# Distance stage of the alignment: squared context chunks summed before the ones-matmul, a separate point at which distance scratch is free, and reordered prefetch loads

A Trainium2 kernel in raw Bass, reviewed for correctness before it was run.

## The reference

~~~python
import numpy as np
import jax
import jax.numpy as jnp
def _softmax(x, axis=-1):
    return jax.nn.softmax(x, axis=axis)
def _gelu(x):
    return jax.nn.gelu(x, approximate=True)
def _silu(x):
    return jax.nn.silu(x)
def _sigmoid(x):
    return jax.nn.sigmoid(x)
def _layernorm(x, axis=-1, eps=1e-05):
    m = jnp.mean(x, axis=axis, keepdims=True)
    v = jnp.var(x, axis=axis, keepdims=True)
    return (x - m) / jnp.sqrt(v + eps)
def _scatter_add(tgt, idx, src, axis=0):
    return tgt.at[idx].add(src)
def _segment_sum(src, seg, n):
    return jax.ops.segment_sum(src, seg, n)
kernel_name = 'mk_perceiver_d1_seqx_r4_6a655e'
def setup_inputs(seed: int=0):
    np.random.seed(seed)
    _w = jnp.asarray
    def _rec_inputs():
        import jax
        import jax.numpy as jnp
        _rk = jax.random.key(seed)
        x = 6.313e-05 + 0.9998 * jax.random.normal(jax.random.fold_in(_rk, 1), (32, 64, 256), jnp.float32)
        _lenS = 64 - jax.random.randint(jax.random.fold_in(_rk, 7), (32,), 0, max(1, 64 // 4) + 1, jnp.int32)
        _lenS2 = 1601 - jax.random.randint(jax.random.fold_in(_rk, 8), (32,), 0, max(1, 1601 // 4) + 1, jnp.int32)
        _ctx_1024P = jax.random.normal(jax.random.fold_in(_rk, 11), (32, 16, 256), jnp.float32)
        _ctx_1024c = jax.random.dirichlet(jax.random.fold_in(_rk, 511), 0.3 * jnp.ones((16,), jnp.float32), (32, 1601))
        _ctx_1024t = jnp.einsum('bsk,bkd->bsd', _ctx_1024c, _ctx_1024P)
        _ctx_1024t = _ctx_1024t * jax.lax.rsqrt(jnp.mean(jnp.square(_ctx_1024t)) + 1e-12) * 0.953939
        ctx_1024 = -0.000214406 + 1.00034 * (_ctx_1024t + 0.3 * jax.random.normal(jax.random.fold_in(_rk, 611), (32, 1601, 256), jnp.float32))
        return (x, ctx_1024)
    x, ctx_1024 = _rec_inputs()
    def _L0_xattn_setup():
        import jax, jax.numpy as jnp
        import numpy as np
        from jax import lax
        BIG = jnp.float32(1e+30)
        def _pairwise_euclidean(a, b):
            aa = jnp.sum(a * a, axis=-1)[:, None]
            bb = jnp.sum(b * b, axis=-1)[None, :]
            ab = a @ b.T
            return jnp.sqrt(jnp.maximum(aa + bb - 2.0 * ab, 0.0))
        def _dtw_cost(D):
            row0 = jnp.cumsum(D[0])
            def row_step(prev_row, d_row):
                first = d_row[0] + prev_row[0]
                def col_step(left, inp):
                    d_ij, up, diag = inp
                    r = d_ij + jnp.minimum(jnp.minimum(up, left), diag)
                    return (r, r)
                _, rest = lax.scan(col_step, first, (d_row[1:], prev_row[1:], prev_row[:-1]))
                row = jnp.concatenate([first[None], rest])
                return (row, row)
            _, rows = lax.scan(row_step, row0, D[1:])
            return jnp.concatenate([row0[None], rows], axis=0)
        def _backtrack(R, T1, T2):
            L = T1 + T2 - 1
            def step(carry, _):
                i, j, done = carry
                valid = jnp.logical_not(done)
                cd = jnp.where((i > 0) & (j > 0), R[jnp.maximum(i - 1, 0), jnp.maximum(j - 1, 0)], BIG)
                cu = jnp.where(i > 0, R[jnp.maximum(i - 1, 0), j], BIG)
                cl = jnp.where(j > 0, R[i, jnp.maximum(j - 1, 0)], BIG)
                choice = jnp.argmin(jnp.stack([cd, cu, cl]))
                ni = jnp.where(choice <= 1, i - 1, i)
                nj = jnp.where((choice == 0) | (choice == 2), j - 1, j)
                at_origin = (i == 0) & (j == 0)
                ni = jnp.where(at_origin, 0, ni)
                nj = jnp.where(at_origin, 0, nj)
                return ((ni, nj, done | at_origin), (i, j, valid))
            init = (jnp.int32(T1 - 1), jnp.int32(T2 - 1), jnp.bool_(False))
            _, (i_idx, j_idx, valid) = lax.scan(step, init, None, length=L)
            return (i_idx, j_idx, valid)
        def _align_one(small, large):
            T_small, d = small.shape
            T_large = large.shape[0]
            D = _pairwise_euclidean(small, large)
            R = _dtw_cost(D)
            i_idx, j_idx, valid = _backtrack(R, T_small, T_large)
            contrib = small[i_idx] * valid[:, None].astype(small.dtype)
            expanded = jnp.zeros((T_large, d), dtype=small.dtype).at[j_idx].add(contrib)
            return expanded
        key = jax.random.key(seed)
        k1, k2 = jax.random.split(key)
        teacher = jax.random.normal(k1, (16, 100, 256), dtype=jnp.float32)
        student = jax.random.normal(k2, (16, 150, 256), dtype=jnp.float32)
        return {'teacher_features': teacher, 'student_features': student}
    _L0_xattn_all = _L0_xattn_setup()
    _L0_xattn_in = {k: v for k, v in _L0_xattn_all.items() if k in ()}
    del _L0_xattn_all
    def _L0_attn_setup():
        import jax, jax.numpy as jnp
        import numpy as np
        B, T, D, NH = (4, 512, 256, 16)
        HD = D // NH
        def _rwkv7_forward(x, Wr, Wk, Wv, Ww, Wo):
            b, t, d = x.shape
            nh, hd = (NH, d // NH)
            r = jax.nn.sigmoid(x @ Wr.T).reshape(b, t, nh, hd)
            k = (x @ Wk.T).reshape(b, t, nh, hd)
            v = (x @ Wv.T).reshape(b, t, nh, hd)
            w = (jax.nn.sigmoid(x @ Ww.T) * 0.99).reshape(b, t, nh, hd)
            def step(state, inp):
                w_t, k_t, v_t, r_t = inp
                state = state * w_t[..., :, None] + v_t[..., :, None] * k_t[..., None, :]
                out_t = r_t * state.sum(-1)
                return (state, out_t)
            seq = (jnp.moveaxis(w, 1, 0), jnp.moveaxis(k, 1, 0), jnp.moveaxis(v, 1, 0), jnp.moveaxis(r, 1, 0))
            state0 = jnp.zeros((b, nh, hd, hd), dtype=x.dtype)
            _, outs = jax.lax.scan(step, state0, seq)
            out = jnp.moveaxis(outs, 0, 1).reshape(b, t, d)
            eps = jnp.asarray(jnp.finfo(out.dtype).eps, out.dtype)
            out = out * jax.lax.rsqrt(jnp.mean(out * out, axis=-1, keepdims=True) + eps)
            return out @ Wo.T
        key = jax.random.key(seed)
        ks = jax.random.split(key, 6)
        scale = 0.02
        x = jax.random.normal(ks[0], (B, T, D), dtype=jnp.float32)
        Wr = jax.random.normal(ks[1], (D, D), dtype=jnp.float32) * scale
        Wk = jax.random.normal(ks[2], (D, D), dtype=jnp.float32) * scale
        Wv = jax.random.normal(ks[3], (D, D), dtype=jnp.float32) * scale
        Ww = jax.random.normal(ks[4], (D, D), dtype=jnp.float32) * scale
        Wo = jax.random.normal(ks[5], (D, D), dtype=jnp.float32) * scale
        return {'x': x, 'Wr': Wr, 'Wk': Wk, 'Wv': Wv, 'Ww': Ww, 'Wo': Wo}
    _L0_attn_all = _L0_attn_setup()
    _L0_attn_in = {k: v for k, v in _L0_attn_all.items() if k in ('Wr', 'Wk', 'Wv', 'Ww', 'Wo')}
    del _L0_attn_all
    def _L0_ffn_setup():
        import jax, jax.numpy as jnp
        import numpy as np
        DIM = 256
        HIDDEN = 704
        N_EXPERTS = 8
        TOP_K = 2
        B, S = (4, 512)
        def _ffn(x, w1, w2, w3):
            h = jax.nn.silu(x @ w1.T) * (x @ w3.T)
            return h @ w2.T
        key = jax.random.key(seed)
        ks = jax.random.split(key, 9)
        scale = 1.0 / np.sqrt(DIM)
        x = jax.random.normal(ks[0], (B, S, DIM), dtype=jnp.float32)
        gate_w = jax.random.normal(ks[1], (N_EXPERTS, DIM), dtype=jnp.float32) * scale
        w1 = jax.random.normal(ks[2], (N_EXPERTS, HIDDEN, DIM), dtype=jnp.float32) * scale
        w2 = jax.random.normal(ks[3], (N_EXPERTS, DIM, HIDDEN), dtype=jnp.float32) * (1.0 / np.sqrt(HIDDEN))
        w3 = jax.random.normal(ks[4], (N_EXPERTS, HIDDEN, DIM), dtype=jnp.float32) * scale
        sw1 = jax.random.normal(ks[5], (HIDDEN, DIM), dtype=jnp.float32) * scale
        sw2 = jax.random.normal(ks[6], (DIM, HIDDEN), dtype=jnp.float32) * (1.0 / np.sqrt(HIDDEN))
        sw3 = jax.random.normal(ks[7], (HIDDEN, DIM), dtype=jnp.float32) * scale
        return {'x': x, 'gate_w': gate_w, 'w1': w1, 'w2': w2, 'w3': w3, 'sw1': sw1, 'sw2': sw2, 'sw3': sw3}
    _L0_ffn_all = _L0_ffn_setup()
    _L0_ffn_in = {k: v for k, v in _L0_ffn_all.items() if k in ('gate_w', 'w1', 'w2', 'w3', 'sw1', 'sw2', 'sw3')}
    del _L0_ffn_all
    return {'x': x, 'ctx_1024': ctx_1024, 'L0_attn_Wr': _L0_attn_in['Wr'], 'L0_attn_Wk': _L0_attn_in['Wk'], 'L0_attn_Wv': _L0_attn_in['Wv'], 'L0_attn_Ww': _L0_attn_in['Ww'], 'L0_attn_Wo': _L0_attn_in['Wo'], 'L0_ffn_gate_w': _L0_ffn_in['gate_w'], 'L0_ffn_w1': _L0_ffn_in['w1'], 'L0_ffn_w2': _L0_ffn_in['w2'], 'L0_ffn_w3': _L0_ffn_in['w3'], 'L0_ffn_sw1': _L0_ffn_in['sw1'], 'L0_ffn_sw2': _L0_ffn_in['sw2'], 'L0_ffn_sw3': _L0_ffn_in['sw3']}
def reference(x, ctx_1024, L0_attn_Wr, L0_attn_Wk, L0_attn_Wv, L0_attn_Ww, L0_attn_Wo, L0_ffn_gate_w, L0_ffn_w1, L0_ffn_w2, L0_ffn_w3, L0_ffn_sw1, L0_ffn_sw2, L0_ffn_sw3):
    import jax
    import jax.numpy as jnp
    def _L0_xattn_ref(teacher_features, student_features):
        import jax, jax.numpy as jnp
        import numpy as np
        from jax import lax
        BIG = jnp.float32(1e+30)
        def _pairwise_euclidean(a, b):
            aa = jnp.sum(a * a, axis=-1)[:, None]
            bb = jnp.sum(b * b, axis=-1)[None, :]
            ab = a @ b.T
            return jnp.sqrt(jnp.maximum(aa + bb - 2.0 * ab, 0.0))
        def _dtw_cost(D):
            row0 = jnp.cumsum(D[0])
            def row_step(prev_row, d_row):
                first = d_row[0] + prev_row[0]
                def col_step(left, inp):
                    d_ij, up, diag = inp
                    r = d_ij + jnp.minimum(jnp.minimum(up, left), diag)
                    return (r, r)
                _, rest = lax.scan(col_step, first, (d_row[1:], prev_row[1:], prev_row[:-1]))
                row = jnp.concatenate([first[None], rest])
                return (row, row)
            _, rows = lax.scan(row_step, row0, D[1:])
            return jnp.concatenate([row0[None], rows], axis=0)
        def _backtrack(R, T1, T2):
            L = T1 + T2 - 1
            def step(carry, _):
                i, j, done = carry
                valid = jnp.logical_not(done)
                cd = jnp.where((i > 0) & (j > 0), R[jnp.maximum(i - 1, 0), jnp.maximum(j - 1, 0)], BIG)
                cu = jnp.where(i > 0, R[jnp.maximum(i - 1, 0), j], BIG)
                cl = jnp.where(j > 0, R[i, jnp.maximum(j - 1, 0)], BIG)
                choice = jnp.argmin(jnp.stack([cd, cu, cl]))
                ni = jnp.where(choice <= 1, i - 1, i)
                nj = jnp.where((choice == 0) | (choice == 2), j - 1, j)
                at_origin = (i == 0) & (j == 0)
                ni = jnp.where(at_origin, 0, ni)
                nj = jnp.where(at_origin, 0, nj)
                return ((ni, nj, done | at_origin), (i, j, valid))
            init = (jnp.int32(T1 - 1), jnp.int32(T2 - 1), jnp.bool_(False))
            _, (i_idx, j_idx, valid) = lax.scan(step, init, None, length=L)
            return (i_idx, j_idx, valid)
        def _align_one(small, large):
            T_small, d = small.shape
            T_large = large.shape[0]
            D = _pairwise_euclidean(small, large)
            R = _dtw_cost(D)
            i_idx, j_idx, valid = _backtrack(R, T_small, T_large)
            contrib = small[i_idx] * valid[:, None].astype(small.dtype)
            expanded = jnp.zeros((T_large, d), dtype=small.dtype).at[j_idx].add(contrib)
            return expanded
        return jax.vmap(_align_one)(teacher_features, student_features)
    def _L0_attn_ref(x, Wr, Wk, Wv, Ww, Wo):
        import jax, jax.numpy as jnp
        import numpy as np
        B, T, D, NH = (4, 512, 256, 16)
        HD = D // NH
        def _rwkv7_forward(x, Wr, Wk, Wv, Ww, Wo):
            b, t, d = x.shape
            nh, hd = (NH, d // NH)
            r = jax.nn.sigmoid(x @ Wr.T).reshape(b, t, nh, hd)
            k = (x @ Wk.T).reshape(b, t, nh, hd)
            v = (x @ Wv.T).reshape(b, t, nh, hd)
            w = (jax.nn.sigmoid(x @ Ww.T) * 0.99).reshape(b, t, nh, hd)
            def step(state, inp):
                w_t, k_t, v_t, r_t = inp
                state = state * w_t[..., :, None] + v_t[..., :, None] * k_t[..., None, :]
                out_t = r_t * state.sum(-1)
                return (state, out_t)
            seq = (jnp.moveaxis(w, 1, 0), jnp.moveaxis(k, 1, 0), jnp.moveaxis(v, 1, 0), jnp.moveaxis(r, 1, 0))
            state0 = jnp.zeros((b, nh, hd, hd), dtype=x.dtype)
            _, outs = jax.lax.scan(step, state0, seq)
            out = jnp.moveaxis(outs, 0, 1).reshape(b, t, d)
            eps = jnp.asarray(jnp.finfo(out.dtype).eps, out.dtype)
            out = out * jax.lax.rsqrt(jnp.mean(out * out, axis=-1, keepdims=True) + eps)
            return out @ Wo.T
        return _rwkv7_forward(x, Wr, Wk, Wv, Ww, Wo)
    def _L0_ffn_ref(x, gate_w, w1, w2, w3, sw1, sw2, sw3):
        import jax, jax.numpy as jnp
        import numpy as np
        DIM = 256
        HIDDEN = 704
        N_EXPERTS = 8
        TOP_K = 2
        B, S = (4, 512)
        def _ffn(x, w1, w2, w3):
            h = jax.nn.silu(x @ w1.T) * (x @ w3.T)
            return h @ w2.T
        Bx, Sx, D = x.shape
        xf = x.reshape(-1, D)
        logits = xf @ gate_w.T
        scores = jax.nn.softmax(logits, axis=-1)
        topk_scores, topk_idx = jax.lax.top_k(scores, TOP_K)
        topk_scores = topk_scores / (jnp.sum(topk_scores, axis=-1, keepdims=True) + 1e-20)
        y = jnp.zeros_like(xf)
        for e in range(N_EXPERTS):
            we = jnp.sum(jnp.where(topk_idx == e, topk_scores, 0.0), axis=-1)
            y = y + we[:, None] * _ffn(xf, w1[e], w2[e], w3[e])
        y = y.reshape(Bx, Sx, D)
        return y + _ffn(x, sw1, sw2, sw3)
    x = x + _L0_xattn_ref(ctx_1024, _layernorm(x, axis=-1))
    x = x + _L0_attn_ref(_layernorm(x, axis=-1), L0_attn_Wr, L0_attn_Wk, L0_attn_Wv, L0_attn_Ww, L0_attn_Wo)
    x = x + _L0_ffn_ref(_layernorm(x, axis=-1), L0_ffn_gate_w, L0_ffn_w1, L0_ffn_w2, L0_ffn_w3, L0_ffn_sw1, L0_ffn_sw2, L0_ffn_sw3)
    return x
_drawn_inputs = setup_inputs
def setup_inputs(seed=0):
    import zlib
    import numpy as np
    out = dict(_drawn_inputs(seed))
    spreads = {}
    factors = {'L0_attn_Wr': 8.0,
     'L0_attn_Wk': 8.0,
     'L0_attn_Wv': 8.0,
     'L0_attn_Ww': 8.0,
     'L0_attn_Wo': 8.0,
     'L0_ffn_gate_w': 8.0,
     'L0_ffn_w1': 8.0,
     'L0_ffn_w2': 8.0,
     'L0_ffn_w3': 8.0,
     'L0_ffn_sw1': 8.0,
     'L0_ffn_sw2': 8.0,
     'L0_ffn_sw3': 8.0}
    for name, (base, spread) in spreads.items():
        noise = np.random.default_rng([zlib.crc32(name.encode()), seed]).standard_normal(out[name].shape)
        drawn = base * np.exp(spread * noise) if base else spread * noise
        out[name] = jnp.asarray(drawn.astype(out[name].dtype))
    for name, factor in factors.items():
        out[name] = (out[name] * factor).astype(out[name].dtype)
    return out
~~~

## The kernel before

This version passed the check below.

Parts that the change does not touch are left out, as marked.

~~~python
from contextlib import ExitStack
import numpy as np
import concourse.bass as bass
from concourse import mybir
F32 = mybir.dt.float32
BF16 = mybir.dt.bfloat16
I32 = mybir.dt.int32
U32 = mybir.dt.uint32
ALU = mybir.AluOpType
ACT = mybir.ActivationFunctionType
AX = mybir.AxisListType
P = 128
B, T, D = 32, 64, 256
N = 1601
KC = D // P
TILES = B * T // P
SEGS = 8
L = -(-N // SEGS)
GB = P // SEGS
GROUPS = B // GB
STEPS = T + SEGS - 1
SLOTS = STEPS + 1
W = L + 1
BIG = 1e30
QC = 2 * L
QUARTERS = SEGS // 2
HC = 2 * QC
CT = -(-N // P)
CTH = -(-CT // 2)
ROWS_RING = 5
HEADS, HD = 16, 16
CH = 512
CHUNKS = B * T // CH
CTILES = CH // P
E, HID = 8, 704
HH = HID // 2
HC3 = -(-HH // P)
LAST = 4
LEAD = 8
CB = 4
MOE_TILES = 2 * TILES + E - 1
EPS_LN = 1e-5
EPS_RMS = float(np.finfo(np.float32).eps)
TIE = -4e-37
HALF_RSQRT_MAGIC = float(0x5F3759DF - 0x00800000)
# ... lines 46 to 92 left out
def build(nc, x, ctx_nat, ctx_tr, wr_t, wk, wv_t, ww_t, wo_t, gate_t, w1_t, w3_t, w2_t, out):
    stack = ExitStack()
    with stack:
        sem = lambda name: stack.enter_context(nc.semaphore(name))
        psum = [stack.enter_context(nc.psum_tensor(f"bank{i}", [P, 512], F32)) for i in range(8)]
# ... lines 98 to 100 left out
        latents2 = nc.dram_tensor("latents2", (B * T, D), F32).ap()
        sorted_out = nc.dram_tensor("sorted_out", (MOE_TILES * P, D), F32).ap()
# ... lines 103 to 144 left out
        TABLE = SLOTS * W * 4
        PATH = -(-(ROWS_RING * CTH * D + 4 * CT * T + 2 * (T + 1) + 16) * 4 // 32) * 32
        HALF_TILES = 2 * (2 * HH + HC3 * P) * 4
        table_at = [zone(max(TABLE, PATH + HALF_TILES)), zone(TABLE)]
        work_at = cursor[0]
        W_UP, W_DN = 2 * KC * HID * 4, 2 * HC3 * D * 4
# ... lines 151 to 226 left out
        c_ident = pool.do(lambda e: e.affine_select(out=ident[:, :], in_=ident[:, :], compare_op=ALU.not_equal, fill=1.0,
                                                    base=0, pattern=[[-1, P]], channel_multiplier=1), c0)
        c_lane = pool.do(lambda e: e.iota(lane_i[:, :], [[0, 1]], base=0, channel_multiplier=1))
        iota = lambda tile_, pattern, base, step: pool.do(lambda e: e.iota(
            tile_, pattern, base=base, channel_multiplier=step, allow_small_or_imprecise_dtypes=True))
        c_rowP = iota(rowP[:, :], [[P, CT]], 1, 1)
        c_row = iota(row1[:, :], [[1, L]], 1, 0)
        c_step = iota(inject[:, :], [[1, STEPS]], 0, 0)
        c_expert = iota(expert_io[:, :], [[1, E]], 0, 0)
        c_b0 = pool.do(lambda e: e.memset(blocks[:, :], 1.0))
        heads_view = blocks[:, :].rearrange("p (h c) -> p h c", c=HD)
        c_b1 = pool.do(lambda e: e.affine_select(out=heads_view, in_=heads_view, compare_op=ALU.is_ge, fill=0.0, base=0,
                                                 pattern=[[-HD, P // HD], [0, HD]], channel_multiplier=1), c_b0)
        c_blocks = pool.do(lambda e: e.affine_select(out=heads_view, in_=heads_view, compare_op=ALU.is_ge, fill=0.0,
                                                     base=HD - 1, pattern=[[HD, P // HD], [0, HD]],
                                                     channel_multiplier=-1), c_b1)
        c_t0 = pool.do(lambda e: e.memset(before[:, :], 1.0))
        c_before = pool.do(lambda e: e.affine_select(out=before[:, :], in_=before[:, :], compare_op=ALU.is_gt, fill=0.0,
                                                     base=0, pattern=[[1, P]], channel_multiplier=-1), c_t0)
        c_ones = dve.do(lambda e: e.memset(ones[:, :], 1.0))
# ... lines 247 to 252 left out
        t1 = dve.do(lambda e: e.tensor_scalar(shift_rows[:, :], seg[:, :], float(L), None, ALU.mult), c_seg)
        c_row1 = dve.do(lambda e: e.tensor_scalar(row1[:, :], row1[:, :], shift_rows[:, 0:1], None, ALU.add), t1, c_row)
        c_row75 = dve.do(lambda e: e.tensor_scalar(row75[:, :], row1[:, :], -0.25, None, ALU.add), c_row1)
        t2 = dve.do(lambda e: e.tensor_scalar(inject[:, :], inject[:, :], seg[:, 0:1], None, ALU.subtract), c_seg, c_step)
        c_inject = dve.do(lambda e: e.tensor_scalar(inject[:, :], inject[:, :], float(T), float(N), ALU.is_ge, ALU.mult), t2)
        bank_free = [None] * 8
        def layer_norm(src_, dst, n, *ready):
# ... lines 260 to 264 left out
            v, r, a, c, d = mv[:, 0:n, 1], ln_a[:, 0:n], ln_b[:, 0:n], ln_c[:, 0:n], ln_d[:, 0:n]
            k = dve.do(lambda e: e.tensor_scalar(a, v, EPS_LN, None, ALU.add), last)
            k1 = act.do(lambda e: e.activation(r, a, ACT.Sqrt), k)
            yield
            k2 = dve.do(lambda e: e.reciprocal(c, r), k1)
            k3 = dve.do(lambda e: e.tensor_tensor(d, r, r, ALU.mult), k1)
            k4 = dve.do(lambda e: e.tensor_tensor(d, a, d, ALU.subtract), k3)
            k5 = dve.do(lambda e: e.scalar_tensor_tensor(d, d, 0.5, c, ALU.mult, ALU.mult), k4, k2)
            k6 = dve.do(lambda e: e.tensor_tensor(r, r, d, ALU.add), k5)
            k7 = dve.do(lambda e: e.reciprocal(c, r), k6)
            yield
            dve.wait(k7)
            for t in range(n):
                last = dve.do(lambda e: e.tensor_scalar(dst[:, t, :], src_[:, t, :], mv[:, t, 0:1], ln_c[:, t:t + 1],
                                                        ALU.subtract, ALU.mult))
                if t % 2:
                    yield
            return last
        def transpose_pair(src_, t, dst, scale, bank, *ready):
            pe.wait(bank_free[bank], c_ident, *ready)
            for k in range(KC):
                for j in range(2):
                    tick = pe.do(lambda e: e.transpose(psum[bank][:, (2 * k + j) * P:(2 * k + j + 1) * P],
                                                       src_[:, t + j, k * P:(k + 1) * P], ident[:, :]))
            bank_free[bank] = act.do(lambda e: e.activation(dst, psum[bank][:, :].rearrange("p (k n) -> p k n", k=KC),
                                                            ACT.Copy, scale=scale), tick, *ready)
            return bank_free[bank]
        x_tiles = x.rearrange("b t d -> (b t) d").rearrange("(n p) d -> p n d", p=P)
        latents_ready = {}
        lat_got = {}
        def load_latents():
            for c in range(CHUNKS):
                lat_got[c] = Slot(sem(f"lat_in{c}")).dma(sp, lat[:, c * CTILES:(c + 1) * CTILES, :],
                                                         x_tiles[:, c * CTILES:(c + 1) * CTILES, :])
        def latents(c):
            t0 = c * CTILES
            tiles = slice(t0, t0 + CTILES)
            part = latn[c % 2]
            done = yield from layer_norm(lat[:, tiles, :], part, CTILES, lat_got[c], latents_ready.get(t0 - 2 * CTILES))
            for t in range(t0, t0 + CTILES):
                norm_sq = act.do(lambda e: e.activation(lat[:, t, :], part[:, t - t0, :], ACT.Square,
                                                        accum_out=bb[:, t:t + 1]), done)
            for t in range(t0, t0 + CTILES, 2):
                turned = transpose_pair(part, t - t0, latT[:, :, t * P:(t + 2) * P], -2.0, 6 + t // 2 % 2, done)
                latents_ready[t] = latents_ready[t + 1] = turned
            for t in range(t0, t0 + CTILES):
                latents_ready[t] = turned
            yield
        ctxT_in = [Slot(sem(f"ctxT_in{i}")) for i in range(4)]
        ctxT_free, ctxT_got = [[], [], [], []], {}
        LOADS = 2 * TILES
        ctxT_of = lambda n: n % 4 if n < LOADS // GROUPS else n % 2
        dist_out = [Slot(sem(f"dist_out{i}")) for i in range(2)]
        dist_sent = [None, None]
        sq_free, unit_free = [None, None], [None, None]
        table_ready = {}
        def load_ctxT(n):
            i = ctxT_of(n)
            pair, half = divmod(n, 2)
            c0, c1 = half * HC, min(N, (half + 1) * HC)
            for b in range(2):
                ctxT_got[n] = ctxT_in[i].dma(
                    sp, ctxT[i][:, b, :, 0:c1 - c0],
                    ctx_tr[2 * pair + b].rearrange("(k p) i -> p k i", p=P)[:, :, c0:c1], *ctxT_free[i])
        def clear_table(g, *ready):
            tb = table[g]
            pool.do(lambda e: e.memset(tb[:, 0:SEGS, :], BIG), *ready)
            pool.do(lambda e: e.memset(tb[:, T + 1:SLOTS, :], BIG))
            pool.do(lambda e: e.memset(tb[:, SEGS:T + 1, 1 + N - (SEGS - 1) * L:W], BIG))
            return pool.do(lambda e: e.memset(tb[:, SEGS:T + 1, 0:1], BIG))
        def unit_rows(u):
            return min(N, (u % QUARTERS + 1) * QC) - u % QUARTERS * QC
        def squares(u):
            n, q = divmod(u, 2)
            nq, i = unit_rows(u), u % 2
            return act.do(lambda e: e.activation(sq[i][:, :, :, 0:nq], ctxT[ctxT_of(n)][:, :, :, q * QC:q * QC + nq], ACT.Square),
                          ctxT_got[n], sq_free[i])
        def distance_products(u, squared):
            n, half = divmod(u, 2)
            pair, q = divmod(u, QUARTERS)
            nq, i, bank = unit_rows(u), u % 2, u % 3
            ps = psum[bank]
            pe.wait(ctxT_got[n], bank_free[bank], latents_ready[pair], c_ones)
            for k in range(KC):
                for b in range(2):
                    read_ctxT = pe.do(lambda e: e.matmul(
                        ps[b * T:(b + 1) * T, 0:nq], latT[:, k, pair * P + b * T:pair * P + (b + 1) * T],
                        ctxT[ctxT_of(n)][:, b, k, half * QC:half * QC + nq], start=(k == 0), stop=False))
            for k in range(KC):
                for b in range(2):
                    tick = pe.do(lambda e: e.matmul(ps[b * T:(b + 1) * T, 0:nq], ones[:, 0:T], sq[i][:, b, k, 0:nq],
                                                    start=False, stop=(k == KC - 1)), squared)
            sq_free[i] = tick
            if half:
                ctxT_free[ctxT_of(n)] = [read_ctxT, squared]
                following = [m for m in range(n + 1, LOADS) if ctxT_of(m) == ctxT_of(n)]
                if following:
                    load_ctxT(following[0])
            return tick
        def distance_roots(u, product, dve_busy):
            pair, i, nq, bank = u // QUARTERS, u % 2, unit_rows(u), u % 3
            zi, ri = z[i][:, 0:nq], root[i][:, 0:nq]
            if dve_busy:
                z_done = act.do(lambda e: e.activation(zi, psum[bank][:, 0:nq], ACT.Relu, bias=bb[:, pair:pair + 1]),
                                product, unit_free[i])
            else:
                z_done = dve.do(lambda e: e.tensor_scalar(zi, psum[bank][:, 0:nq], bb[:, pair:pair + 1], 0.0, ALU.add,
                                                          ALU.max), product, unit_free[i])
            bank_free[bank] = z_done
            root_done = act.do(lambda e: e.activation(ri, zi, ACT.Sqrt, bias=tiny[:, 0:1]), z_done, unit_free[i], c_tiny)
            sq_done = act.do(lambda e: e.activation(root2[i][:, 0:nq], ri, ACT.Square), root_done)
            return sq_done
        def distance_finish(u, rooted, cleared, dve_busy):
            pair, q = divmod(u, QUARTERS)
            i, nq = u % 2, unit_rows(u)
            zi, ri, di = z[i][:, 0:nq], root[i][:, 0:nq], dist[i][:, 0:nq]
            r2 = root2[i][:, 0:nq]
            err = dve.do(lambda e: e.tensor_tensor(zi, zi, r2, ALU.subtract), rooted)
            slope = dve.do(lambda e: e.tensor_scalar(r2.bitcast(I32), r2.bitcast(I32), -0.5, HALF_RSQRT_MAGIC,
                                                     ALU.mult, ALU.add), err)
            corr = dve.do(lambda e: e.tensor_tensor(zi, zi, r2, ALU.mult), slope)
            done = (pool if dve_busy else dve).do(lambda e: e.tensor_tensor(di, ri, zi, ALU.add), corr, dist_sent[i])
            unit_free[i] = done
            g = pair * 2 // GB
            for s in range(2):
                m = min(L, nq - s * L)
                sg = 2 * q + s
                part = 2 * pair % GB * SEGS + sg
                dist_sent[i] = dist_out[i].dma(
                    sp, table[g][part:part + SEGS + 1:SEGS, 1 + sg:1 + sg + T, 1:1 + m],
                    dist[i][:, s * L:s * L + m], done, cleared)
        def distances(g, cleared, dve_busy):
            per = QUARTERS * TILES // GROUPS
            units = range(g * per, (g + 1) * per)
            squared = squares(units[0])
            rooted = None
            for u in units:
                ready = u + 1 in units and (u + 1) // 2 in ctxT_got
                ahead = squares(u + 1) if ready else None
                product = distance_products(u, squared)
                rooting = distance_roots(u, product, dve_busy)
                if rooted:
                    distance_finish(u - 1, rooted, cleared, dve_busy)
                rooted = rooting
                if u + 1 in units:
                    squared = ahead or squares(u + 1)
                yield
            distance_finish(u, rooted, cleared, dve_busy)
            table_ready[g] = list(dist_sent)
        down = [31] + list(range(31))
        upwards = list(range(1, 32)) + [0]
        shift_free, code_free, min_free = [None], [None, None], [None, None]
        path_ready = {}
        def align(g):
            tb = table[g]
            dve.wait(*table_ready[g], c_first, c_start, c_row1, c_inject, c_nlast)
            pool.wait(*table_ready[g], c_row75)
            def codes(k0, n, ready):
                mins = col_min[k0 // CB % 2][:, 0:n, :]
                left, diag, up = tb[:, k0:k0 + n, 1:W], tb[:, k0:k0 + n, 0:L], tb[:, k0 + 1:k0 + n + 1, 0:L]
                i = k0 // CB % 2
                a, c = above[i][:, 0:n, :], across[i][:, 0:n, :]
                side = pool.do(lambda e: e.tensor_tensor(c, left, diag, ALU.subtract), *ready, code_free[i])
                gain = pool.do(lambda e: e.tensor_tensor(a, up, mins, ALU.subtract))
                min_free[i] = gain
                yield
                sign = act.do(lambda e: e.activation(c, c, ACT.Sign, bias=tiny[:, 0:1]), side, c_tiny)
                half = act.do(lambda e: e.activation(c, c, ACT.Copy, scale=-0.25), sign)
                yield
                yield
                tied = dve.do(lambda e: e.scalar_tensor_tensor(a, c, TIE, a, ALU.mult, ALU.add), half, gain)
                rc = pool.do(lambda e: e.tensor_tensor(c, bc(row75[:, :], n, 1), c, ALU.add), tied)
                yield
                yield
                code_free[i] = dve.do(lambda e: e.scalar_tensor_tensor(left, a, 0.0, c, ALU.is_gt, ALU.mult), rc)
            halo = scan_done = None
            under_way = []
            for step in range(STEPS):
# ... lines 443 to 450 left out
                if step:
                    halo = shift_free[0] = dve.do(lambda e: e.tensor_scalar(cur[:, 0:1], shifted[:, 0:1],
                                                                            first_big[:, 0:1], None, ALU.max), sh)
                first = start[:, 0:1] if step == 0 else cur[:, 0:1]
                scan_done = dve.do(lambda e: e.tensor_tensor_scan(cur[:, 1:W], cm, cur[:, 1:W], first, ALU.min, ALU.add), m, halo)
                if step % CB == CB - 1 or step == STEPS - 1:
                    k0 = step // CB * CB
                    under_way = under_way[-1:] + [codes(k0, step + 1 - k0, [scan_done, halo])]
                    next(under_way[-1])
                yield
            run(under_way[0])
            run(under_way[1])
            th, best = threshold[g], above[0][:, 0, :]
            t_old = dve.do(lambda e: e.memset(th[:, STEPS:SLOTS], float(N)), *code_free)
            for step in range(STEPS - 1, -1, -1):
                code, old, new = tb[:, step, 1:W], th[:, step + 1:step + 2], th[:, step:step + 1]
                a = dve.do(lambda e: e.scalar_tensor_tensor(best, row1[:, :], old, code, ALU.is_le, ALU.mult), t_old)
                s = dve.do(lambda e: e.stream_shuffle(shifted[:, 0:1], old, upwards), shift_free[0], t_old)
                r = dve.do(lambda e: e.tensor_reduce(reach[:, 0:1], best, AX.X, ALU.max), a)
                t_old = dve.do(lambda e: e.scalar_tensor_tensor(new, shifted[:, 0:1], not_last[:, 0:1], reach[:, 0:1],
                                                                ALU.mult, ALU.max), s, r)
                shift_free[0] = t_old
                if step >= T:
                    t_old = dve.do(lambda e: e.tensor_tensor(new, new, inject[:, step:step + 1], ALU.max), t_old)
                yield
            path_ready[g] = t_old
        load_latents()
        for n in range(4):
            load_ctxT(n)
        run(latents(0))
        cleared0 = clear_table(0)
        interleave(distances(0, cleared0, False), (step for c in range(1, CHUNKS) for step in latents(c)), lambda n: 1)
        cleared1 = clear_table(1, *everyone())
        interleave(distances(1, cleared1, True), align(0), lambda n: CB if n * CB < STEPS else CB + 1)
        distances_done = everyone() + [t for t in dist_sent]
        table0_done = Tick(dve.sem, dve.count)
        x_in = Slot(sem("x_in"))
        got_x = x_in.dma(sp, xr[:, :, :], x_tiles, *distances_done)
        rows_in = [Slot(sem(f"rows_in{i}")) for i in range(ROWS_RING)]
        rows_free, rows_got = [table0_done] * ROWS_RING, {}
        path_free, ends_free, cuts_free = [table0_done] * 3, [table0_done], [table0_done] * 2
        added, masked = {}, {}
        def load_rows(n):
            if n >= 2 * B:
                return
            pair, half, b = n // 4, n // 2 % 2, n % 2
            i, t0 = n % ROWS_RING, half * CTH
            r0, r1 = t0 * P, min(N, (t0 + CTH) * P)
            full = (r1 - r0) // P
            source = ctx_nat[2 * pair + b]
            rows_got[n] = rows_in[i].dma(sp, rows_c[i][:, 0:full, :],
                                         source[r0:r0 + full * P, :].rearrange("(t p) d -> p t d", p=P), rows_free[i])
            if r0 + full * P < r1:
                rows_got[n] = rows_in[i].dma(sp, rows_c[i][0:r1 - r0 - full * P, full, :], source[r0 + full * P:r1, :])
        def path_mask(b):
            if b >= B or b // GB not in path_ready or b in masked:
                return
            g, i, row, m = b // GB, b % 2, b % GB * SEGS, b % 3
            tick = pe.do(lambda e: e.matmul(psum[2][:, 0:T + 1], ident[:, row:row + 1].to_broadcast([P, P]),
                                            threshold[g][:, 0:T + 1], start=True, stop=True), bank_free[2], path_ready[g])
            bank_free[2] = cut = act.do(lambda e: e.activation(cuts[i][:, :], psum[2][:, 0:T + 1], ACT.Copy), tick,
                                        cuts_free[i])
            rp, lo, hi = bc(rowP[:, :], T, 2), bc(cuts[i][:, 0:T], CT, 1), bc(cuts[i][:, 1:T + 1], CT, 1)
            dve.do(lambda e: e.tensor_tensor(from_row[:, :, :], rp, lo, ALU.is_ge), cut, ends_free[0], c_rowP)
            h = dve.do(lambda e: e.tensor_tensor(to_row[:, :, :], rp, hi, ALU.is_le))
            cuts_free[i] = h
            masked[b] = ends_free[0] = pool.do(lambda e: e.tensor_tensor(
                on_path[m][:, :, :], from_row[:, :, :], to_row[:, :, :], ALU.mult), h, path_free[m])
        def add_rows(pairs, split=True):
            for pair in pairs:
# ... lines 521 to 524 left out
                for half in range(2):
                    loads = [4 * pair + 2 * half + b for b in range(2)]
                    pe.wait(*(rows_got[n] for n in loads))
                    for t in range(half * CTH, min(CT, (half + 1) * CTH)):
                        k = min(P, N - t * P)
                        for b in range(2):
                            tick = pe.do(lambda e: e.matmul(
                                psum[bank][b * T:(b + 1) * T, 0:D], on_path[(2 * pair + b) % 3][0:k, t, :],
                                rows_c[loads[b] % ROWS_RING][0:k, t - half * CTH, :], start=(t == 0), stop=(t == CT - 1)))
                    for n in loads:
                        rows_free[n % ROWS_RING] = tick
                    for n in loads:
                        load_rows(n + ROWS_RING)
                    if split:
                        yield
                for b in range(2):
                    path_free[(2 * pair + b) % 3] = tick
                bank_free[bank] = added[pair] = dve.do(lambda e: e.tensor_tensor(
                    xr[:, pair, :], xr[:, pair, :], psum[bank][:, 0:D], ALU.add), tick, got_x)
                yield
        rec_in = Slot(sem("rec_in"))
        def load_recurrence():
            for tile_, source in ((w_k, wk), (w_r, wr_t), (w_v, wv_t), (w_w, ww_t), (w_o, wo_t), (w_g, gate_t)):
                got = rec_in.dma(sp, tile_[:, :, :], source.rearrange("(k p) n -> p k n", p=P), *distances_done)
            return got
        def key_weights(got):
            for k in range(KC):
                pe.wait(got, c_blocks, bank_free[3 + k])
                for oc in range(KC):
                    tick = pe.do(lambda e: e.matmul(psum[3 + k][:, oc * P:(oc + 1) * P], w_k[:, oc, k * P:(k + 1) * P],
                                                    blocks[:, :], start=True, stop=True))
                bank_free[3 + k] = act.do(lambda e: e.activation(w_ks[:, k, :], psum[3 + k][:, 0:D], ACT.Copy), tick, got)
            return bank_free[3 + KC - 1]
        latents2_out = Slot(sem("latents2_out"))
        chunk_end = {-1: []}
        h2T_ready, h2T_free = {}, [None, None]
        stored = [None]
        def recurrence(c):
            t0 = c * CTILES
            free = chunk_end[c - 1]
            y_done = yield from layer_norm(xr[:, t0:t0 + CTILES, :], hn, CTILES, *(added[t] for t in range(t0, t0 + CTILES)),
                                *free, stored[0], *distances_done)
            yield
            for t in range(0, CTILES, 2):
                hT_done = transpose_pair(hn, t, hT[:, :, t * P:(t + 2) * P], 1.0, 3 + t // 2, y_done, *free)
            yield
            def project(w, oc, bank):
                pe.wait(bank_free[bank], hT_done, *recurrence_ready)
                for k in range(KC):
                    tick = pe.do(lambda e: e.matmul(psum[bank][:, :], w[:, k, oc * P:(oc + 1) * P], hT[:, k, :],
                                                    start=(k == 0), stop=(k == KC - 1)))
                return tick
            s_done = m_done = None
            for oc in range(KC):
# ... lines 579 to 665 left out
        def load_source(k):
            if k < MOE_TILES:
                slot = src_in[k % 3]
                slot.count += 16
                pool.wait(*routed_ready, src_free[k % 3])
                pool.engine.indirect_dma_start(
                    out=src[k % 3][:, :], out_offset=None, in_=latents2[:, :],
                    in_offset=bass.IndirectOffsetOnAxis(ap=order[:, k:k + 1], axis=0)).then_inc(slot.sem, 16)
                loaded[k] = Tick(slot.sem, slot.count)
        def experts(units):
            state = {}
            def prepare(j):
# ... lines 678 to 689 left out
                load_source(t + 3)
                bank_free[5] = act.do(lambda e: e.activation(srcT[i][:, :, :], psum[5][:, 0:D].rearrange(
                    "p (k n) -> p k n", k=KC), ACT.Copy), tick, srcT_free[i])
                pe.wait(known["experts"])
# ... lines 694 to 697 left out
            def up(h):
                j, half = divmod(h, 2)
                s, i = state[j], h % 2
                for m in range(2):
# ... lines 702 to 706 left out
                    if m == 0:
                        bank_free[bank] = silu = act.do(lambda e: e.activation(act_s[i][:, :], psum[bank][:, 0:HH], ACT.Silu),
                                                        tick, act_free[i])
                if half:
                    if units[j][0] == "shared":
                        h2T_free[units[j][1] // CTILES % 2] = tick
                    else:
                        srcT_free[units[j][1] % 2] = tick
                bank_free[bank] = act_free[i] = s[("hid", half)] = dve.do(lambda e: e.tensor_tensor(
                    hid[i][:, :], psum[bank][:, 0:HH], act_s[i][:, :], ALU.mult), tick, silu, hid_free[i])
            def turn(h):
# ... lines 718 to 724 left out
                full = HH // P
                a = act.do(lambda e: e.activation(hidT[i][:, 0:full, :], psum[4][:, 0:full * P].rearrange(
                    "p (c n) -> p c n", c=full), ACT.Copy), tick, hidT_free[i])
                r = HH - full * P
# ... lines 729 to 732 left out
            def down_(h):
# ... lines 734 to 745 left out
                if half == 0:
                    return
                if kind == "shared":
                    bank_free[bank] = shared_done[t] = dve.do(lambda e: e.tensor_tensor(
                        xr[:, t, :], xr[:, t, :], psum[bank][:, 0:D], ALU.add), tick, *chunk_end[t // CTILES])
                else:
                    y = t % 2
                    bank_free[bank] = done_ = dve.do(lambda e: e.tensor_copy(y_sb[y][:, :], psum[bank][:, 0:D]), tick,
                                                     y_sent[y], *routed_ready)
                    y_sent[y] = y_out[y].dma(sp, sorted_out[t * P:(t + 1) * P, :], y_sb[y][:, :], done_)
                del state[j]
            n = 2 * len(units)
            prepare(0)
            for h in range(n + 2):
                if h < n:
                    up(h)
                if h % 2 == 0 and h // 2 + 1 < len(units):
                    prepare(h // 2 + 1)
                if 0 <= h - 1 < n:
                    turn(h - 1)
                if 0 <= h - 2 < n:
                    down_(h - 2)
                yield
        def load_weights(slot, up_tile, dn_tile, n, *ready, parts=("up", "dn")):
            if "up" in parts:
                for m, source in enumerate((w1_t, w3_t)):
                    tick = slot.dma(sp, up_tile[:, m, :, :], source[n].rearrange("(k p) n -> p k n", p=P), *ready)
            if "dn" in parts:
                full = HH // P
                for half in range(2):
                    r0 = half * HH
                    slot.dma(sp, dn_tile[:, half * HC3:half * HC3 + full, :],
                             w2_t[n, r0:r0 + full * P, :].rearrange("(k p) n -> p k n", p=P), *ready)
                    tick = slot.dma(sp, dn_tile[0:HH - full * P, half * HC3 + full, :], w2_t[n, r0 + full * P:r0 + HH, :])
            return tick
        for n in range(ROWS_RING):
            load_rows(n)
        recurrence_got = load_recurrence()
        recurrence_ready = []
        shared_ready = load_weights(Slot(sem("shared_in")), ws_up, ws_dn, E, *distances_done)
        shared_tiles = lambda tiles: experts([("shared", t) for t in tiles])
        def behind_first():
            yield from add_rows(range(0, 4))
            recurrence_ready.append(key_weights(recurrence_got))
            yield from together(recurrence(0), add_rows(range(4, 8)))
            yield from together(recurrence(1), shared_tiles(range(0, 4)))
        interleave(align(1), behind_first(), lambda n: n % 2 if n > LEAD else 0)
        table1_done = Tick(dve.sem, dve.count)
        up_in, dn_in = Slot(sem("up_in")), Slot(sem("dn_in"))
        run(together(add_rows(range(8, 12), split=False), shared_tiles(range(4, 8))))
        run(together(recurrence(2), add_rows(range(12, 16))))
        path_done = everyone()
        for n in range(E):
            dn_got = load_weights(dn_in, None, w_dn[:, n], n, *path_done, parts=("dn",))
        early = (align_end - table_at[1]) // W_UP
        for n in range(early):
            load_weights(up_in, w_up[:, n], None, n, table1_done, parts=("up",))
        run(together(recurrence(3), shared_tiles(range(8, 10))))
        rec_done = [*everyone(), stored[0]]
        for n in range(early, E):
            up_got = load_weights(up_in, w_up[:, n], None, n, *rec_done, parts=("up",))
        counts, totals = psum[5][:, 0:TILES * E], psum[5][:, TILES * E:2 * TILES * E]
        places = psum[5][:, 2 * TILES * E:2 * TILES * E + MOE_TILES]
        known = {}
        def slots():
            c_reset = dve.do(lambda e: e.memset(reset[:, :, :], 1.0), *rec_done)
            c_reset = dve.do(lambda e: e.memset(reset[:, :, 0:1], 0.0), c_reset)
            c_tile = pool.do(lambda e: e.iota(tile_io[:, :], [[1, MOE_TILES]], base=0, channel_multiplier=0,
                                              allow_small_or_imprecise_dtypes=True), *rec_done)
            c_no = pool.do(lambda e: e.iota(tile_no[:, :], [[1, MOE_TILES]], base=0, channel_multiplier=0,
                                            allow_small_or_imprecise_dtypes=True))
            c_no = pool.do(lambda e: e.iota(place_no[:, :], [[1, P]], base=0, channel_multiplier=0,
                                            allow_small_or_imprecise_dtypes=True))
            c_no = pool.do(lambda e: e.iota(token_no[:, :], [[P, TILES]], base=0, channel_multiplier=1,
                                            allow_small_or_imprecise_dtypes=True))
            both = dve.do(lambda e: e.tensor_tensor(prod[:, :, :], chosen[:, 0, :, :], chosen[:, 1, :, :], ALU.add), *rec_done)
            flat = lambda tile_: tile_[:, :, :].rearrange("p t e -> p (t e)")
            pe.wait(bank_free[5], c_before, both)
# ... lines 824 to 826 left out
            s2 = dve.do(lambda e: e.tensor_tensor_scan(incl[:, :, :].rearrange("p e t -> p (e t)"),
                                                       reset[:, :, :].rearrange("p e t -> p (e t)"),
                                                       tot_e[:, :, :].rearrange("p e t -> p (e t)"), 0.0, ALU.mult, ALU.add),
                        s1, c_reset)
            yield
            s3 = dve.do(lambda e: e.tensor_scalar(tiles_i[:, :], incl[:, :, TILES - 1], float(P - 1), None, ALU.add), s2)
            s4 = dve.do(lambda e: e.tensor_single_scalar(tiles_i[:, :], tiles_i[:, :], 7, ALU.logical_shift_right), s3)
            s5 = dve.do(lambda e: e.tensor_copy(tiles_f[:, :], tiles_i[:, :]), s4)
            s6 = dve.do(lambda e: e.tensor_tensor_scan(tiles_cum[:, :], ones[:, 0:E], tiles_f[:, :], 0.0, ALU.mult, ALU.add), s5)
            s7 = dve.do(lambda e: e.tensor_tensor(cmp[:, :, :], bc(tile_io[:, :], E, 2), bc(tiles_cum[:, :], MOE_TILES, 1),
                                                  ALU.is_ge), s6, c_tile)
            s8 = dve.do(lambda e: e.tensor_reduce(tile_io[:, :], cmp[:, :, :], AX.X, ALU.add), s7)
            known["experts"] = dve.do(lambda e: e.tensor_scalar(tile_expert[:, :], tile_io[:, :], float(E - 1), None, ALU.min), s8)
            yield
            p0 = dve.do(lambda e: e.tensor_tensor(tiles_f[:, :], tiles_cum[:, :], tiles_f[:, :], ALU.subtract), s6)
            p1 = dve.do(lambda e: e.tensor_tensor(incl[:, :, :], incl[:, :, :], tot_e[:, :, :], ALU.subtract), s3)
            p2 = dve.do(lambda e: e.tensor_tensor(base[:, :, :], counts.rearrange("p (t e) -> p t e", e=E),
                                                  incl[:, :, :].rearrange("p e t -> p t e"), ALU.add), p1)
            p3 = dve.do(lambda e: e.scalar_tensor_tensor(base[:, :, :], bc(tiles_f[:, :], TILES, 1), float(P), base[:, :, :],
                                                         ALU.mult, ALU.add), p0, p2)
            for k in range(2):
                p4 = dve.do(lambda e: e.tensor_tensor(prod[:, :, :], chosen[:, k, :, :], base[:, :, :], ALU.mult), p3, s0)
                p3 = dve.do(lambda e: e.tensor_reduce(slot_f[:, :, k], prod[:, :, :], AX.X, ALU.add), p4)
            slots_known = dve.do(lambda e: e.tensor_copy(slot_i[:, :, :], slot_f[:, :, :]), p3)
            yield
# ... lines 852 to 876 left out
            routed_ready.extend([order_known, slots_known, known["experts"], stored[0]])
        run(together(slots(), shared_tiles(range(10, TILES - LAST))))
        weights_ready = [up_got, dn_got]
        for k in range(3):
# ... lines 881 to 885 left out
        back_in = [Slot(sem(f"back_in{t}")) for t in range(TILES)]
        pool.wait(*experts_done)
        for t in range(TILES):
            for k in range(2):
# ... lines 890 to 906 left out
def kernel(x, ctx_1024, L0_attn_Wr, L0_attn_Wk, L0_attn_Wv, L0_attn_Ww, L0_attn_Wo, L0_ffn_gate_w,
# ... lines 908 to 918 left out
    aps = [nc.dram_tensor(n, a.shape, mybir.dt.from_np(a.dtype), kind="ExternalInput").ap() for n, a in arrays.items()]
    result = nc.dram_tensor("out_dram", (B, T, D), F32, kind="ExternalOutput").ap()
# ... lines 921 to 923 left out
~~~

## The change

While the first group's distances are computed, GpSimd has little to do, so it adds the two 128-row chunks of squared context values. TensorE then needs one ones-matmul per batch instead of two. The second group keeps the old form, because GpSimd is then busy with the alignment codes. The point at which the distance scratch may be overwritten is recorded at the end of `distances(g)` rather than after the whole alignment. The weight loads that depend only on that point are queued ahead of the row loads, which need table 0.

~~~diff
--- before.py
+++ after.py
@@ -316,9 +316,9 @@
         ctxT_of = lambda n: n % 4 if n < LOADS // GROUPS else n % 2
         dist_out = [Slot(sem(f"dist_out{i}")) for i in range(2)]
         dist_sent = [None, None]
         sq_free, unit_free = [None, None], [None, None]
-        table_ready = {}
+        table_ready, scratch_free = {}, {}
         def load_ctxT(n):
             i = ctxT_of(n)
             pair, half = divmod(n, 2)
             c0, c1 = half * HC, min(N, (half + 1) * HC)
@@ -333,31 +333,38 @@
             pool.do(lambda e: e.memset(tb[:, SEGS:T + 1, 1 + N - (SEGS - 1) * L:W], BIG))
             return pool.do(lambda e: e.memset(tb[:, SEGS:T + 1, 0:1], BIG))
         def unit_rows(u):
             return min(N, (u % QUARTERS + 1) * QC) - u % QUARTERS * QC
+        summed = lambda u: u < QUARTERS * TILES // GROUPS
         def squares(u):
             n, q = divmod(u, 2)
             nq, i = unit_rows(u), u % 2
-            return act.do(lambda e: e.activation(sq[i][:, :, :, 0:nq], ctxT[ctxT_of(n)][:, :, :, q * QC:q * QC + nq], ACT.Square),
-                          ctxT_got[n], sq_free[i])
+            read = act.do(lambda e: e.activation(sq[i][:, :, :, 0:nq], ctxT[ctxT_of(n)][:, :, :, q * QC:q * QC + nq],
+                                                 ACT.Square), ctxT_got[n], sq_free[i])
+            if not summed(u):
+                return read, read
+            return read, pool.do(lambda e: e.tensor_tensor(sq[i][:, :, 0, 0:nq], sq[i][:, :, 0, 0:nq],
+                                                           sq[i][:, :, 1, 0:nq], ALU.add), read)
         def distance_products(u, squared):
             n, half = divmod(u, 2)
             pair, q = divmod(u, QUARTERS)
             nq, i, bank = unit_rows(u), u % 2, u % 3
             ps = psum[bank]
+            ctxT_squared, squared = squared
             pe.wait(ctxT_got[n], bank_free[bank], latents_ready[pair], c_ones)
             for k in range(KC):
                 for b in range(2):
                     read_ctxT = pe.do(lambda e: e.matmul(
                         ps[b * T:(b + 1) * T, 0:nq], latT[:, k, pair * P + b * T:pair * P + (b + 1) * T],
                         ctxT[ctxT_of(n)][:, b, k, half * QC:half * QC + nq], start=(k == 0), stop=False))
-            for k in range(KC):
+            chunks = 1 if summed(u) else KC
+            for k in range(chunks):
                 for b in range(2):
                     tick = pe.do(lambda e: e.matmul(ps[b * T:(b + 1) * T, 0:nq], ones[:, 0:T], sq[i][:, b, k, 0:nq],
-                                                    start=False, stop=(k == KC - 1)), squared)
+                                                    start=False, stop=(k == chunks - 1)), squared)
             sq_free[i] = tick
             if half:
-                ctxT_free[ctxT_of(n)] = [read_ctxT, squared]
+                ctxT_free[ctxT_of(n)] = [read_ctxT, ctxT_squared]
                 following = [m for m in range(n + 1, LOADS) if ctxT_of(m) == ctxT_of(n)]
                 if following:
                     load_ctxT(following[0])
             return tick
@@ -410,8 +417,9 @@
                     squared = ahead or squares(u + 1)
                 yield
             distance_finish(u, rooted, cleared, dve_busy)
             table_ready[g] = list(dist_sent)
+            scratch_free[g] = [*everyone(), *dist_sent]
         down = [31] + list(range(31))
         upwards = list(range(1, 32)) + [0]
         shift_free, code_free, min_free = [None], [None, None], [None, None]
         path_ready = {}
@@ -481,9 +489,9 @@
         cleared0 = clear_table(0)
         interleave(distances(0, cleared0, False), (step for c in range(1, CHUNKS) for step in latents(c)), lambda n: 1)
         cleared1 = clear_table(1, *everyone())
         interleave(distances(1, cleared1, True), align(0), lambda n: CB if n * CB < STEPS else CB + 1)
-        distances_done = everyone() + [t for t in dist_sent]
+        distances_done = scratch_free[1]
         table0_done = Tick(dve.sem, dve.count)
         x_in = Slot(sem("x_in"))
         got_x = x_in.dma(sp, xr[:, :, :], x_tiles, *distances_done)
         rows_in = [Slot(sem(f"rows_in{i}")) for i in range(ROWS_RING)]
@@ -777,13 +785,13 @@
                     slot.dma(sp, dn_tile[:, half * HC3:half * HC3 + full, :],
                              w2_t[n, r0:r0 + full * P, :].rearrange("(k p) n -> p k n", p=P), *ready)
                     tick = slot.dma(sp, dn_tile[0:HH - full * P, half * HC3 + full, :], w2_t[n, r0 + full * P:r0 + HH, :])
             return tick
-        for n in range(ROWS_RING):
-            load_rows(n)
         recurrence_got = load_recurrence()
         recurrence_ready = []
         shared_ready = load_weights(Slot(sem("shared_in")), ws_up, ws_dn, E, *distances_done)
+        for n in range(ROWS_RING):
+            load_rows(n)
         shared_tiles = lambda tiles: experts([("shared", t) for t in tiles])
         def behind_first():
             yield from add_rows(range(0, 4))
             recurrence_ready.append(key_weights(recurrence_got))
~~~

## The check

The check is the build for the chip, then a run in the instruction-level simulator with its race detector on. The run must end, and the outputs must be finite and agree with the reference within bounds. The ways it can end:

A. it passes
B. a data race: two accesses to the same memory (SBUF, PSUM or DRAM) that nothing orders, a PSUM bank conflict among them
C. a semaphore race: a wait that different increments can meet, or an increment or clear that is not ordered with a wait and can change what the wait sees
D. deadlock or hang: instructions wait on each other for ever, whether the build finds the cycle, the simulator stops, or the run times out
E. NaN or inf turns up in an output or on the way
F. wrong values: finite, but they differ from the reference by more than the check allows
G. a read of memory that was never written or still holds another tile's data, or an access out of bounds
H. the build refuses the kernel: no space, an operand or instruction that the hardware rules do not allow, or a check of the builder such as low-precision accumulation
I. the chip stops the program with an error

## The review, before the run

**sq tiles (most changed).** For `u < 32` the chain on `sq[i]` has three steps.
- ScalarE writes both chunks, after `ctxT_got[n], sq_free[i]`.
- GpSimd adds chunk 1 into chunk 0 in place, after `read`.
- TensorE reads chunk 0, after the GpSimd tick `squared`.

ScalarE rewrites the tile at `u + 2` after `sq_free[i]`, the TensorE tick of `u`. That tick follows the GpSimd add, so the add's read of chunk 1 is ordered transitively. The kernel already relied on this kind of chain: in the second group `unit_free` is a GpSimd tick that covers earlier VectorE reads of `root2`.

`squares(u + 2)` is emitted in trip `u + 1`, after `distance_products(u)` has set `sq_free`. At the group border, `squares(32)` waits for the matmuls of unit 30, so the form can change safely.

**ctxT tiles.** GpSimd never reads `ctxT`. The readers are TensorE (`read_ctxT`) and ScalarE (`ctxT_squared`). Both are in `ctxT_free`, and the earlier half's readers come before them on the same engines. Unpacking `ctxT_squared, squared = squared` matches both returns of `squares`. A tuple is truthy, so `ahead or squares(u + 1)` still works.

**Matmul group.** With `chunks = 1`, the order is two context products per batch half (the first with start) and then one ones-product with `stop=(k == chunks - 1)`, which is true. The halves lie at partitions 0 and 64, so their quadrants differ. Banks still rotate by `u % 3` under `bank_free`.

**Bounds.** `L = 201` and `QC = 402`; the last quarter has 395 columns. The add covers only `0:nq`, which ScalarE has just written. `summed` is true for 4·16/2 = 32 units, exactly group 0.

**Deadlock.** Each new wait names a tick emitted earlier. GpSimd waits for ScalarE, which waits for TensorE of unit `u - 2` and a load already queued. GpSimd's `clear_table(0)` memsets only delay the first add.

**Scratch-free point.** `scratch_free[1]` is taken after the last `distance_finish` and holds all engine counts plus both `dist_sent` ticks. That covers `ctxT`, `sq`, `z`, `root`, `dist` and the latents work.

What it could lose is the tail of `align(0)`. The pace gives 18·4 + 14·5 = 142 steps over 32 units, and `align(0)` yields 71 + 71 = 142 times. If `interleave` steps the second generator after each yield of the first, the whole alignment is already in the snapshot.

If a tail did remain, it would touch only table 0, thresholds and alignment scratch. `align(1)` uses the same alignment scratch while `xr` and the weights are live, so those cannot overlap it. Table 0's new tenants wait separately: `rows_free`, `path_free`, `ends_free` and `cuts_free` all start at `table0_done`, taken from the final VectorE count. GpSimd's last table reads precede that through `rc`. The expert half tiles, if they share the zone, come after `h2T`, hence after `added`, hence after the rows.

**SP order.** `load_recurrence` and the shared weights now come before `load_rows`. Each has its own slot and cumulative count, so no wait meets another stream's increments. Nothing SP waits for depends on a later SP load. `rows_got` is filled before `behind_first` runs.

**Operands.** The add works on SBUF and touches no PSUM, which the Trainium skill page "PSUM — Partial Sum Buffer" forbids to GpSimd. The `sq` allocation is not shown. The precision of the distance path and the single ones operand imply fp32.

**Numerics.** The add rounds once per fp32 pair of squares, roughly 1e-7 each. Over 128 rows this is about 1e-6 on a squared distance of some 500, whose ulp is about 3e-5. One PSUM accumulation disappears. A rounding step could still flip a near-tie in a path whose cumulative cost reaches about 36,000, where an ulp is 0.004. The previous version carried noise of the same size and passed.

**Least trust:** the shortened `distances_done`, because the memory layout is not shown. After it, near-tied paths in group 0.

A 88%, B 4%, C 1%, D 1%, E 0.5%, F 4%, G 0.5%, H 1%, I 0%.

Forecast: A

## The result

The version passed the check.

## Why

One passing run is shown, and the version before it passed the same check. The orderings below are read from the code; no variant with an order left out was run.

**The in-place add on `sq[i]`.** For the 32 units of group 0 (`QUARTERS * TILES // GROUPS` = 4·16/2), three engines share the tile.
- ScalarE writes both chunks after `ctxT_got[n], sq_free[i]`.
- GpSimd adds chunk 1 into chunk 0 after `read`.
- TensorE multiplies chunk 0 after `squared`, which `squares` now returns as the GpSimd tick.

The rewrite at `u + 2` waits for `sq_free[i]`, the TensorE tick of `u`. That tick comes after the add, so one tick covers both readers. Had the matmul waited for the ScalarE tick instead, it would have raced the add and could have missed chunk 1's squares (not run).

**The same predicate on both sides.** `summed(u)` decides in `squares` whether the add is made and in `distance_products` how many chunks are multiplied. Changing only one side would be wrong: with the add made and `range(KC)` kept, chunk 1 would count twice (not run). At the border, `squares(32)` uses `sq[0]` and waits for the matmuls of unit 30, so the two forms do not mix.

**The accumulation group.** The context products set `start=(k == 0)` and `stop=False`. The one ones-product per batch closes the group with `stop=(k == chunks - 1)`, and `chunks` is 1 there. The bank still waits for `bank_free[bank]`.

**The context tiles.** `ctxT_free` holds `[read_ctxT, ctxT_squared]`, the last TensorE read and the ScalarE read. The new GpSimd add reads only `sq`, so it need not appear. Using the GpSimd tick there would still be safe, only later.

**No cycle.** The add of `u` waits for ScalarE of `u`. ScalarE waits for TensorE of `u - 2` and for a context load. Both were emitted earlier in code order, since `squares(u + 1)` comes after the products of `u - 1`.

**The earlier scratch point.** `scratch_free[1]` is taken after the last `distance_finish`, so `everyone()` and `dist_sent` cover all work on the distance scratch. If `interleave` counts trips from 0 and steps the second generator after each yield of the first, the pace gives 18·4 + 14·5 = 142 steps, equal to the 142 yields printed for `align(0)`; if the lines left out of its loop hold no further yield, all of its instructions would then precede the snapshot too. The row, path and cut buffers, which by `PATH` appear to reuse table 0's zone, start from a separate wait on `table0_done`; the first waits of the half tiles that `HALF_TILES` adds to that zone are not all printed. GpSimd's reads of the table precede that count: VectorE's last code write waits for `rc`, which follows `side` and `gain` on GpSimd.

**The load order on SP.** `load_rows` fills `rows_got` before `behind_first` starts. The recurrence weights, the shared weights and each row buffer have their own `Slot`. The weights wait only for `distances_done`, which `x_in` has already waited for, so moving them ahead adds no new dependency.

**Numerics.** The add rounds each pair of squares once, in fp32 if `sq` is fp32, and PSUM then accumulates half as many ones-products. The outputs agreed with the reference within bounds.

**Not settled.** The bodies of `interleave` and `everyone`, the memory layout and the allocation of `sq` stand in lines left out. Whether the new snapshot differs at all from the old one, and which tiles reuse the distance scratch, cannot be read here. That no used path changed at a near-tie is not shown either; only agreement within the check's bounds is.

## On a chip

The pass does not show that near-tied alignment paths fall the same way on silicon, where rounding in the products, the GpSimd add or the square root may differ from the simulator; nothing shown settles that. The Trainium skill page "GPSIMD Engine Reference" warns that consecutive GpSimd instructions do not synchronise its cores; the new add reads only what ScalarE wrote, on the same partitions as its output and after a wait, so the code gives that hazard no opening.

## The review in hindsight

The forecast was right. The deciding step was following `sq[i]` through ScalarE, GpSimd, TensorE and back to ScalarE, and seeing that `sq_free[i]`, a TensorE tick, also covers the GpSimd read of chunk 1. The second was asking what `scratch_free[1]` could lose against the old `distances_done`. The review listed what might remain, the tail of `align(0)`, and did not rest on the step count alone.

One link was thin. The tail was said to touch "table 0, thresholds and alignment scratch", but the argument through `align(1)` covers only scratch that both groups share. `threshold[g]` is per group. What closes it is that `path_mask` still reads `threshold[g]` while `xr` and the weights are live, so they cannot share its bytes. The sentence on the expert half tiles was marked with "if": the printed `zone(max(TABLE, PATH + HALF_TILES))` points to a shared zone, but the placement itself stands in lines left out.

## What to carry to other kernels

When a step on another engine is put between a producer and its consumer, check that the consumer waits for the new step, and that the tick which frees the buffer comes after every reader, the new one included. When two forms of a computation coexist, check that one predicate governs both the writing and the reading side, and look at the first unit after the switch. When a "free from here" point is taken earlier, list what may still be running at that point and find for each such buffer either a separate wait or a proof that the new tenants cannot share it.
